# Fused DLRM tower: exact fp32 picking of team 1's first row blocks, one-hot split between Vector and Scalar engines, and a reordered tail of transposes, dots and MLP sums

A Trainium2 kernel in raw Bass, reviewed for correctness before it was run.

## The reference

~~~python
import numpy as np
import jax
import jax.numpy as jnp
def _softmax(x, axis=-1):
    return jax.nn.softmax(x, axis=axis)
def _gelu(x):
    return jax.nn.gelu(x, approximate=True)
def _silu(x):
    return jax.nn.silu(x)
def _sigmoid(x):
    return jax.nn.sigmoid(x)
def _layernorm(x, axis=-1, eps=1e-05):
    m = jnp.mean(x, axis=axis, keepdims=True)
    v = jnp.var(x, axis=axis, keepdims=True)
    return (x - m) / jnp.sqrt(v + eps)
def _scatter_add(tgt, idx, src, axis=0):
    return tgt.at[idx].add(src)
def _segment_sum(src, seg, n):
    return jax.ops.segment_sum(src, seg, n)
kernel_name = 'mk_dlrm_tower_d1_rec_r8_de08eb'
def setup_inputs(seed: int=0):
    np.random.seed(seed)
    _w = jnp.asarray
    def _rec_inputs():
        import jax
        import jax.numpy as jnp
        _tk = jax.random.key(seed)
        dense_ctx = jax.random.normal(jax.random.fold_in(_tk, 190), (512, 16), jnp.float32)
        ids = jnp.stack([jax.random.randint(jax.random.fold_in(_tk, 200 + f), (512,), 0, v, jnp.int32) for f, v in enumerate([1000, 1250, 1250, 125000, 12500, 1000, 12500, 12500, 12500, 12500, 1250, 1000, 1000, 1000, 1250, 12500, 1250, 1250, 1250, 12500, 12500, 1000, 1000, 1000, 1250, 1250, 1000, 1000, 1000, 1250, 1250, 1250])], axis=1)
        tbl_0 = 0.05 * jax.random.normal(jax.random.fold_in(_tk, 500 + 0), (1000, 128), jnp.float32)
        tbl_1 = 0.05 * jax.random.normal(jax.random.fold_in(_tk, 500 + 1), (1250, 128), jnp.float32)
        tbl_2 = 0.05 * jax.random.normal(jax.random.fold_in(_tk, 500 + 2), (1250, 128), jnp.float32)
        tbl_3 = 0.05 * jax.random.normal(jax.random.fold_in(_tk, 500 + 3), (125000, 128), jnp.float32)
        tbl_4 = 0.05 * jax.random.normal(jax.random.fold_in(_tk, 500 + 4), (12500, 128), jnp.float32)
        tbl_5 = 0.05 * jax.random.normal(jax.random.fold_in(_tk, 500 + 5), (1000, 128), jnp.float32)
        tbl_6 = 0.05 * jax.random.normal(jax.random.fold_in(_tk, 500 + 6), (12500, 128), jnp.float32)
        tbl_7 = 0.05 * jax.random.normal(jax.random.fold_in(_tk, 500 + 7), (12500, 128), jnp.float32)
        tbl_8 = 0.05 * jax.random.normal(jax.random.fold_in(_tk, 500 + 8), (12500, 128), jnp.float32)
        tbl_9 = 0.05 * jax.random.normal(jax.random.fold_in(_tk, 500 + 9), (12500, 128), jnp.float32)
        tbl_10 = 0.05 * jax.random.normal(jax.random.fold_in(_tk, 500 + 10), (1250, 128), jnp.float32)
        tbl_11 = 0.05 * jax.random.normal(jax.random.fold_in(_tk, 500 + 11), (1000, 128), jnp.float32)
        tbl_12 = 0.05 * jax.random.normal(jax.random.fold_in(_tk, 500 + 12), (1000, 128), jnp.float32)
        tbl_13 = 0.05 * jax.random.normal(jax.random.fold_in(_tk, 500 + 13), (1000, 128), jnp.float32)
        tbl_14 = 0.05 * jax.random.normal(jax.random.fold_in(_tk, 500 + 14), (1250, 128), jnp.float32)
        tbl_15 = 0.05 * jax.random.normal(jax.random.fold_in(_tk, 500 + 15), (12500, 128), jnp.float32)
        tbl_16 = 0.05 * jax.random.normal(jax.random.fold_in(_tk, 500 + 16), (1250, 128), jnp.float32)
        tbl_17 = 0.05 * jax.random.normal(jax.random.fold_in(_tk, 500 + 17), (1250, 128), jnp.float32)
        tbl_18 = 0.05 * jax.random.normal(jax.random.fold_in(_tk, 500 + 18), (1250, 128), jnp.float32)
        tbl_19 = 0.05 * jax.random.normal(jax.random.fold_in(_tk, 500 + 19), (12500, 128), jnp.float32)
        tbl_20 = 0.05 * jax.random.normal(jax.random.fold_in(_tk, 500 + 20), (12500, 128), jnp.float32)
        tbl_21 = 0.05 * jax.random.normal(jax.random.fold_in(_tk, 500 + 21), (1000, 128), jnp.float32)
        tbl_22 = 0.05 * jax.random.normal(jax.random.fold_in(_tk, 500 + 22), (1000, 128), jnp.float32)
        tbl_23 = 0.05 * jax.random.normal(jax.random.fold_in(_tk, 500 + 23), (1000, 128), jnp.float32)
        tbl_24 = 0.05 * jax.random.normal(jax.random.fold_in(_tk, 500 + 24), (1250, 128), jnp.float32)
        tbl_25 = 0.05 * jax.random.normal(jax.random.fold_in(_tk, 500 + 25), (1250, 128), jnp.float32)
        tbl_26 = 0.05 * jax.random.normal(jax.random.fold_in(_tk, 500 + 26), (1000, 128), jnp.float32)
        tbl_27 = 0.05 * jax.random.normal(jax.random.fold_in(_tk, 500 + 27), (1000, 128), jnp.float32)
        tbl_28 = 0.05 * jax.random.normal(jax.random.fold_in(_tk, 500 + 28), (1000, 128), jnp.float32)
        tbl_29 = 0.05 * jax.random.normal(jax.random.fold_in(_tk, 500 + 29), (1250, 128), jnp.float32)
        tbl_30 = 0.05 * jax.random.normal(jax.random.fold_in(_tk, 500 + 30), (1250, 128), jnp.float32)
        tbl_31 = 0.05 * jax.random.normal(jax.random.fold_in(_tk, 500 + 31), (1250, 128), jnp.float32)
        _rk = jax.random.fold_in(_tk, 7)
        W_top1 = 0.0441942 * jax.random.normal(jax.random.fold_in(_tk, 801), (512, 512), jnp.float32)
        W_top2 = 0.0441942 * jax.random.normal(jax.random.fold_in(_tk, 802), (512, 256), jnp.float32)
        W_top3 = 0.0625 * jax.random.normal(jax.random.fold_in(_tk, 803), (256, 1), jnp.float32)
        b_top1 = jnp.zeros((512,), jnp.float32)
        b_top2 = jnp.zeros((256,), jnp.float32)
        return (dense_ctx, ids, tbl_0, tbl_1, tbl_2, tbl_3, tbl_4, tbl_5, tbl_6, tbl_7, tbl_8, tbl_9, tbl_10, tbl_11, tbl_12, tbl_13, tbl_14, tbl_15, tbl_16, tbl_17, tbl_18, tbl_19, tbl_20, tbl_21, tbl_22, tbl_23, tbl_24, tbl_25, tbl_26, tbl_27, tbl_28, tbl_29, tbl_30, tbl_31, W_top1, b_top1, W_top2, b_top2, W_top3)
    dense_ctx, ids, tbl_0, tbl_1, tbl_2, tbl_3, tbl_4, tbl_5, tbl_6, tbl_7, tbl_8, tbl_9, tbl_10, tbl_11, tbl_12, tbl_13, tbl_14, tbl_15, tbl_16, tbl_17, tbl_18, tbl_19, tbl_20, tbl_21, tbl_22, tbl_23, tbl_24, tbl_25, tbl_26, tbl_27, tbl_28, tbl_29, tbl_30, tbl_31, W_top1, b_top1, W_top2, b_top2, W_top3 = _rec_inputs()
    def _L0_rec_setup():
        import jax, jax.numpy as jnp
        import numpy as np
        N_FEATS = 32
        EMBED_D = 128
        BATCH = 2048
        SELF_INTERACTION = False
        key = jax.random.key(seed)
        x = jax.random.normal(key, (BATCH, N_FEATS, EMBED_D), dtype=jnp.float32)
        return {'x': x}
    _L0_rec_all = _L0_rec_setup()
    _L0_rec_in = {k: v for k, v in _L0_rec_all.items() if k in ()}
    del _L0_rec_all
    return {'dense_ctx': dense_ctx, 'ids': ids, 'tbl_0': tbl_0, 'tbl_1': tbl_1, 'tbl_2': tbl_2, 'tbl_3': tbl_3, 'tbl_4': tbl_4, 'tbl_5': tbl_5, 'tbl_6': tbl_6, 'tbl_7': tbl_7, 'tbl_8': tbl_8, 'tbl_9': tbl_9, 'tbl_10': tbl_10, 'tbl_11': tbl_11, 'tbl_12': tbl_12, 'tbl_13': tbl_13, 'tbl_14': tbl_14, 'tbl_15': tbl_15, 'tbl_16': tbl_16, 'tbl_17': tbl_17, 'tbl_18': tbl_18, 'tbl_19': tbl_19, 'tbl_20': tbl_20, 'tbl_21': tbl_21, 'tbl_22': tbl_22, 'tbl_23': tbl_23, 'tbl_24': tbl_24, 'tbl_25': tbl_25, 'tbl_26': tbl_26, 'tbl_27': tbl_27, 'tbl_28': tbl_28, 'tbl_29': tbl_29, 'tbl_30': tbl_30, 'tbl_31': tbl_31, 'W_top1': W_top1, 'b_top1': b_top1, 'W_top2': W_top2, 'b_top2': b_top2, 'W_top3': W_top3}
def reference(dense_ctx, ids, tbl_0, tbl_1, tbl_2, tbl_3, tbl_4, tbl_5, tbl_6, tbl_7, tbl_8, tbl_9, tbl_10, tbl_11, tbl_12, tbl_13, tbl_14, tbl_15, tbl_16, tbl_17, tbl_18, tbl_19, tbl_20, tbl_21, tbl_22, tbl_23, tbl_24, tbl_25, tbl_26, tbl_27, tbl_28, tbl_29, tbl_30, tbl_31, W_top1, b_top1, W_top2, b_top2, W_top3):
    import jax
    import jax.numpy as jnp
    def _L0_rec_ref(x):
        import jax, jax.numpy as jnp
        import numpy as np
        N_FEATS = 32
        EMBED_D = 128
        BATCH = 2048
        SELF_INTERACTION = False
        B, N, D = x.shape
        dot = jnp.einsum('bnd,bmd->bnm', x, x)
        k = 0 if SELF_INTERACTION else 1
        iu, ju = jnp.triu_indices(N, k=k)
        flat = dot[:, iu, ju]
        return flat
    e = jnp.stack([tbl_0[ids[:, 0]], tbl_1[ids[:, 1]], tbl_2[ids[:, 2]], tbl_3[ids[:, 3]], tbl_4[ids[:, 4]], tbl_5[ids[:, 5]], tbl_6[ids[:, 6]], tbl_7[ids[:, 7]], tbl_8[ids[:, 8]], tbl_9[ids[:, 9]], tbl_10[ids[:, 10]], tbl_11[ids[:, 11]], tbl_12[ids[:, 12]], tbl_13[ids[:, 13]], tbl_14[ids[:, 14]], tbl_15[ids[:, 15]], tbl_16[ids[:, 16]], tbl_17[ids[:, 17]], tbl_18[ids[:, 18]], tbl_19[ids[:, 19]], tbl_20[ids[:, 20]], tbl_21[ids[:, 21]], tbl_22[ids[:, 22]], tbl_23[ids[:, 23]], tbl_24[ids[:, 24]], tbl_25[ids[:, 25]], tbl_26[ids[:, 26]], tbl_27[ids[:, 27]], tbl_28[ids[:, 28]], tbl_29[ids[:, 29]], tbl_30[ids[:, 30]], tbl_31[ids[:, 31]]], axis=1)
    z = _L0_rec_ref(e)
    z = z.reshape(z.shape[0], -1)
    h = jnp.concatenate([z, dense_ctx], axis=1)
    h = jnp.maximum(h @ W_top1 + b_top1, 0.0)
    h = jnp.maximum(h @ W_top2 + b_top2, 0.0)
    y = h @ W_top3
    return y
_drawn_inputs = setup_inputs
def setup_inputs(seed=0):
    import zlib
    import numpy as np
    out = dict(_drawn_inputs(seed))
    spreads = {'b_top1': (0.0, 0.1), 'b_top2': (0.0, 0.1)}
    factors = {}
    for name, (base, spread) in spreads.items():
        noise = np.random.default_rng([zlib.crc32(name.encode()), seed]).standard_normal(out[name].shape)
        drawn = base * np.exp(spread * noise) if base else spread * noise
        out[name] = jnp.asarray(drawn.astype(out[name].dtype))
    for name, factor in factors.items():
        out[name] = (out[name] * factor).astype(out[name].dtype)
    return out
~~~

## The kernel before

This version passed the check below.

~~~python
import concourse.bass as bass
from concourse import mybir
from contextlib import ExitStack
P = 128
B, F, D = 512, 32, 128
ROWS = [1000, 1250, 1250, 125000, 12500, 1000, 12500, 12500, 12500, 12500, 1250, 1000, 1000, 1000,
        1250, 12500, 1250, 1250, 1250, 12500, 12500, 1000, 1000, 1000, 1250, 1250, 1000, 1000,
        1000, 1250, 1250, 1250]
PICK = 15
PICKED = sorted(range(F), key=lambda f: (ROWS[f], f))[:PICK]
GATHERED = [f for f in range(F) if f not in PICKED]
SLOTS = GATHERED + PICKED
GF = len(GATHERED)
KR = [-(-ROWS[f] // P) for f in PICKED]
KRMAX = max(KR)
CHUNK0 = [sum(KR[:t]) for t in range(PICK + 1)]
STEPS = sorted(set(KR))
TEAMS = [[0]] + [[t, t + 1] for t in range(1, PICK, 2)]
NT = len(TEAMS)
KT = [KR[team[0]] for team in TEAMS]
assert PICK % 2 and all(KR[t] == KT[g] for g, team in enumerate(TEAMS) for t in team)
STEP0 = [sum(KT[:g]) for g in range(NT + 1)]
PIECE = 4
PIECES0 = KR[0] // PIECE
PLAIN = 6
LOW_CUT = [4, 4, 2]
def cut(k, sizes):
    at = [0]
    while at[-1] < k:
        at.append(min(k, at[-1] + sizes[min(len(at), len(sizes)) - 1]))
    return list(zip(at[:-1], at[1:]))
LOWS = [[(PLAIN, KT[0])]] + [cut(k, LOW_CUT) for k in KT[1:]]
LOW0 = [sum(len(p) * len(team) for p, team in zip(LOWS[:g], TEAMS[:g])) for g in range(NT + 1)]
BY_ACT = [0, 4, 3, 3, 3, 3, 4, 3]
ACT0 = [sum(BY_ACT[:g]) for g in range(NT + 1)]
DVE0 = [STEP0[g] - ACT0[g] for g in range(NT + 1)]
ACT_K0 = [KT[g] - BY_ACT[g] if g < 4 else 0 for g in range(NT)]
DVE_K0 = [0 if g < 4 else BY_ACT[g] for g in range(NT)]
SPLIT = 6
GRP, BLK = 64, 128
GROUPS, BLOCKS = B // GRP, B // BLK
TB, SUB = 4, 32
MORE = GF - 4 * TB
BANKS = 1 + BLK // SUB
NB = BLOCKS * BANKS
TILES = [TB if k % BANKS else MORE for k in range(NB)]
TILE0 = [sum(TILES[:k]) for k in range(NB + 1)]
TURNED = PICK - 1
HELD, IDS_HELD, HOT, NARROW, ROWS_HELD = 2, 3, 8, 7, 7
WARM = 2
def pace(c):
    blocks = min(51 * c // 20 - 20, CHUNK0[PICK])
    return blocks if blocks < KT[0] else (blocks + KT[0]) // 2
CTX = 16
PAIR_K = 16
PC = F * PAIR_K // P
H1, H2 = 512, 256
N1, N2 = H1 // P, H2 // P
PARTS = [(0, 2), (2, 3), (3, 4)]
def build(nc, row_ids, pick_ids, tables, lone, picked, context, w1, w2, small, y):
    f32, f32r, i32, i16 = mybir.dt.float32, mybir.dt.float32r, mybir.dt.int32, mybir.dt.int16
    ALU = mybir.AluOpType
    ACT = mybir.ActivationFunctionType
    ctx = ExitStack()
    with ctx:
        def sb(name, shape, dt):
            return ctx.enter_context(nc.sbuf_tensor(name, shape, dt))
        def pb(name):
            return ctx.enter_context(nc.psum_tensor(name, [P, B], f32))
        def sem(name):
            return ctx.enter_context(nc.semaphore(name))
        ident = sb("ident", [P, P], f32)
        id_sb = sb("id_sb", [P, 2, TILE0[NB]], i32)
        row_no = sb("row_no", [P, TILE0[NB]], i32)
        rows = sb("rows", [P, ROWS_HELD, TB, D], f32)
        emb = sb("emb", [P, B, F], f32)
        own_row_i = sb("own_row_i", [P, len(STEPS), KRMAX], i32)
        own_row = sb("own_row", [P, len(STEPS), KRMAX], f32)
        pick_id = sb("pick_id", [P, IDS_HELD * 2 * B], i16)
        pick_ids_of = pick_id[:, :].rearrange("p (g t b) -> p g t b", g=IDS_HELD, t=2)
        home = sb("home", [P, HELD * 2 * KRMAX * D], f32)
        table = home[:, :].rearrange("p (g t n) -> p g t n", g=HELD, t=2)
        high = sb("high", [P, HELD, 2, KRMAX * D], f32r)
        low = sb("low", [P, HELD, 2, KRMAX * D], f32r)
        onehot = sb("onehot", [P, HOT, 2, B], f32r)
        late = sb("late", [P, NARROW * B], f32)
        narrow = late[:, :].bitcast(mybir.dt.float16).rearrange("p (n t b) -> p n t b", n=NARROW, t=2)
        dot_sb = home[:, 0:2 * 2 * F * (BLK // 4)].rearrange("p (i c g) -> p i c g", i=2, c=2 * F)
        pairs = sb("pairs", [P, BLOCKS, 4, PC, BLK // 4], f32)
        w1_sb = sb("w1_sb", [P, PC, H1], f32)
        w2_sb = pick_id[:, 0:2 * N1 * H2].bitcast(f32).rearrange("p (n h) -> p n h", n=N1)
        small_sb = sb("small_sb", [P, N1 + 2 * N2], f32)
        h1 = late[:, 0:N1 * B].rearrange("p (n b) -> p n b", n=N1)
        h2 = late[:, N1 * B:(N1 + N2) * B].rearrange("p (n b) -> p n b", n=N2)
        y_row = late[0:1, (N1 + N2) * B:(N1 + N2 + 1) * B]
        b1 = small_sb[:, 0:N1]
        b2 = small_sb[:, N1:N1 + N2]
        w3 = small_sb[:, N1 + N2:N1 + 2 * N2]
        turn_ps = [pb(f"turn_ps{i}") for i in range(2)]
        free_ps = [pb(f"free_ps{i}") for i in range(2)]
        two_ps = [ctx.enter_context(nc.psum_tensor(f"two_ps{i}", [P, 2, B], f32)) for i in range(2)]
        pick_ps = [two_ps[(NT - 1) % 2][:, i, :] for i in range(2)]
        dot_ps = [free_ps, [two_ps[NT % 2][:, i, :] for i in range(2)]]
        h1_ps = [[pick_ps[r % 2][:, BLK * n:BLK * (n + 1)] for n in range(N1)] for r in range(BLOCKS - 1)]
        h1_ps += [[bank[:, 0:BLK] for bank in (turn_ps[0], turn_ps[1], dot_ps[0][1], dot_ps[1][0])]]
        h2_ps = [[dot_ps[0][0][:, 2 * BLK * n:2 * BLK * (n + 1)] for n in range(N2)],
                 [pick_ps[1][:, BLK * n:BLK * (n + 1)] for n in range(N2)],
                 [bank[:, 0:BLK] for bank in (dot_ps[1][1], dot_ps[0][0])]]
        y_ps = [pick_ps[0][0:1, 0:2 * BLK], pick_ps[0][0:1, 2 * BLK:3 * BLK], pick_ps[1][0:1, 0:BLK]]
        last_dot_ps = [dot_ps[1][1], dot_ps[0][1]]
        LAST = BLOCKS - 1
        dot_out = [nc.dram_tensor(f"dot_out{r}", (4, F * (F + 1), BLK // 4), f32).ap() for r in range(BLOCKS)]
        row_ids_in = sem("row_ids_in")
        pick_ids_in = [sem(f"pick_ids_in{g}") for g in range(NT)]
        piece_in = [sem(f"piece_in{j}") for j in range(PIECES0)]
        table_in = [sem(f"table_in{t}") for t in range(PICK)]
        context_in = sem("context_in")
        weights_in = sem("weights_in")
        rows_in = [sem(f"rows_in{i}") for i in range(ROWS_HELD)]
        late_rows_in = sem("late_rows_in")
        stored = sem("stored")
        ident_ready = sem("ident_ready")
        own_rows_made = sem("own_rows_made")
        own_row_ready = sem("own_row_ready")
        row_no_ready = sem("row_no_ready")
        high_ready = sem("high_ready")
        low_ready = sem("low_ready")
        onehot_dve = sem("onehot_dve")
        narrow_ready = sem("narrow_ready")
        onehot_act = sem("onehot_act")
        picked_done = sem("picked_done")
        picked_first = sem("picked_first")
        pick_emb_ready = sem("pick_emb_ready")
        pick_emb_dve = sem("pick_emb_dve")
        turned = sem("turned")
        emb_ready = sem("emb_ready")
        last_emb_dve = sem("last_emb_dve")
        dots = sem("dots")
        dots_act = sem("dots_act")
        dots_dve = sem("dots_dve")
        dots_stored = [sem(f"dots_stored{r}") for r in range(BLOCKS)]
        pairs_in = [sem(f"pairs_in{r}") for r in range(BLOCKS)]
        h1_done = sem("h1_done")
        h1_act = sem("h1_act")
        h1_dve = sem("h1_dve")
        h2_done = sem("h2_done")
        h2_act = sem("h2_act")
        h2_dve = sem("h2_dve")
        y_done = sem("y_done")
        y_copied = sem("y_copied")
        def width(t):
            return KR[t] * D
        def ids_load(queue, g):
            team = TEAMS[g]
            queue.dma_start(pick_ids_of[:, g % IDS_HELD, 0:len(team), :], pick_ids[:, team[0]:team[-1] + 1, :]
                            ).then_inc(pick_ids_in[g], 16)
        def samples(part):
            r0, r1 = PARTS[part]
            return slice(BLK * r0, BLK * r1)
        def dot_cols(r):
            return F if r == LAST else 2 * F
        def copy_dots(copy, grp, j):
            at, c = GRP // 4 * (grp % 2) + GRP // 8 * j, dot_cols(grp // 2)
            return copy(dot_sb[:, grp // 2 % 2, 0:c, at:at + GRP // 8],
                        dot_ps[grp % 2][j][:, 0:GRP // 8 * c].rearrange("p (g c) -> p c g", c=c))
        def dots_store(queue, r, s):
            at = F * (s % 2) if r < LAST else 0
            queue.dma_start(dot_out[r][s, 0:F * F, :].rearrange("(a j) g -> a j g", j=F),
                            dot_sb[32 * s:32 * s + 32, r % 2, at:at + F, :]
                            ).then_inc(dots_stored[r], 16)
        def pairs_load(queue, r, q):
            skewed = dot_out[r].rearrange("s (a x) g -> a s x g", x=F + 1)
            queue.dma_start(pairs[32 * q:32 * q + 32, r, :, :, :].rearrange("a s c g -> a s (c g)"),
                            skewed[:, :, 1 + PC * q:1 + PC * (q + 1), :].rearrange("a s c g -> a s (c g)")
                            ).then_inc(pairs_in[r], 16)
        def y_out(copy, r0, r1, sums):
            return copy(y_row[:, BLK * r0:BLK * r1].rearrange("p (r g s) -> p r s g", r=r1 - r0, s=4),
                        sums.rearrange("p (r s g) -> p r s g", r=r1 - r0, s=4))
        def copy_last_emb(copy, half):
            b0 = B - SUB + SUB // 2 * half
            return copy(emb[:, b0:b0 + SUB // 2, 0:4 * TB],
                        turn_ps[(NB - 1 + half) % 2][:, 0:2 * P].rearrange("p (b f) -> p b f", f=4 * TB))
        def copy_last_dots(copy, half):
            at = BLK // 4 - GRP // 8 + GRP // 16 * half
            return copy(dot_sb[:, LAST % 2, 0:F, at:at + GRP // 16],
                        last_dot_ps[half][:, 0:GRP // 16 * F].rearrange("p (g c) -> p c g", c=F))
        block = ctx.enter_context(nc.Block())
        @block.sync
        def _(sp):
            def table_load(g, i):
                t = TEAMS[g][i]
                if g >= HELD:
                    sp.wait_ge(low_ready, LOW0[g - HELD + 1])
                if g == HELD:
                    sp.wait_ge(picked_done, PLAIN)
                sp.dma_start(table[:, g % HELD, i, 0:width(t)],
                             picked[P * CHUNK0[t]:P * CHUNK0[t + 1], :].rearrange("(p k) d -> p (k d)", k=KR[t])
                             ).then_inc(table_in[t], 16)
            sp.dma_start(id_sb[:, :, :], row_ids).then_inc(row_ids_in, 16)
            first = picked[0:P * KR[0], :].rearrange("(p k) d -> p (k d)", k=KR[0])
            n = PIECE * D
            for j in range(PIECES0):
                sp.dma_start(table[:, 0, 0, n * j:n * (j + 1)], first[:, n * j:n * (j + 1)]).then_inc(piece_in[j], 16)
            ids_load(sp, 1)
            table_load(1, 0)
            table_load(1, 1)
            for g in range(2, NT):
                if g >= IDS_HELD:
                    sp.wait_ge(onehot_dve, DVE0[g - IDS_HELD + 1])
                    if ACT0[g - IDS_HELD + 1]:
                        sp.wait_ge(narrow_ready, ACT0[g - IDS_HELD + 1])
                ids_load(sp, g)
                table_load(g, 0)
                table_load(g, 1)
            for r in range(BLOCKS):
                sp.dma_start(dot_out[r][:, F * F:F * F + CTX, :], context[r]).then_inc(context_in, 16)
            sp.dma_start(small_sb[:, :], small).then_inc(weights_in, 16)
            for c in (0, 2):
                sp.dma_start(w1_sb[:, c:c + 2, :], w1[:, c:c + 2, :]).then_inc(weights_in, 16)
            sp.wait_ge(onehot_dve, DVE0[NT])
            sp.wait_ge(narrow_ready, ACT0[NT])
            sp.dma_start(w2_sb[:, :, :], w2.rearrange("(c p) n -> p c n", p=P)).then_inc(weights_in, 16)
            sp.wait_ge(context_in, 16 * BLOCKS)
            def block_out(r):
                sp.wait_ge(dots_act, 2 * r + 2 + (r == LAST))
                sp.wait_ge(dots_dve, 2 * r + 2)
                for s in mine(r):
                    dots_store(sp, r, s)
            def block_in(r):
                sp.wait_ge(dots_stored[r], 64)
                for q in mine(r):
                    pairs_load(sp, r, q)
            def mine(r):
                return range(4 if r == 2 else 2)
            block_out(0)
            block_in(0)
            block_out(1)
            block_in(1)
            block_out(2)
            block_in(2)
            block_out(LAST)
            block_in(LAST)
            sp.wait_ge(y_copied, 3)
            sp.dma_start(y.rearrange("b o -> o b"), y_row[:, :]).then_inc(stored, 16)
            sp.wait_ge(stored, 16)
        @block.gpsimd
        def _(pool):
            for i, k in enumerate(STEPS):
                pool.iota(own_row_i[:, i, 0:k], [[1, k]], base=0, channel_multiplier=k).then_inc(own_rows_made, 1)
            pool.memset(ident[:, :], 0.0).then_inc(ident_ready, 1)
            pool.wait_ge(ident_ready, 1)
            pool.affine_select(out=ident[:, :], in_=ident[:, :], compare_op=ALU.not_equal, fill=1.0,
                               base=0, pattern=[[-1, P]], channel_multiplier=1).then_inc(ident_ready, 1)
            pool.wait_ge(row_ids_in, 16)
            for k in range(NB):
                if k == 1:
                    pool.wait_ge(row_no_ready, 1)
                if k >= ROWS_HELD:
                    pool.wait_ge(turned, k - ROWS_HELD + 1)
                for i in range(TILES[k]):
                    c = TILE0[k] + i
                    if pace(c) > 0:
                        pool.wait_ge(picked_done, pace(c))
                    one_table = k % BANKS == 0
                    pool.indirect_dma_start(
                        rows[:, k % ROWS_HELD, i, :], None, lone if one_table else tables,
                        bass.IndirectOffsetOnAxis(ap=id_sb[:, 0, c:c + 1] if one_table else row_no[:, c:c + 1], axis=0)
                    ).then_inc(late_rows_in if k == NB - 1 and i >= TB // 2 else rows_in[k % ROWS_HELD], 16)
        @block.vector
        def _(dve):
            def split_low(g, i, k0, k1):
                cols = slice(D * k0, D * k1)
                dve.tensor_tensor(low[:, g % HELD, i, cols], table[:, g % HELD, i, cols], high[:, g % HELD, i, cols],
                                  ALU.subtract).then_inc(low_ready, 1)
            def make_onehots(g, k0, k1):
                n = len(TEAMS[g])
                for k in range(k0, k1):
                    c = STEP0[g] + k
                    if c >= HOT:
                        dve.wait_ge(picked_done, c - HOT + 1)
                    dve.tensor_scalar(onehot[:, c % HOT, 0:n, :], pick_ids_of[:, g % IDS_HELD, 0:n, :],
                                      own_row[:, STEPS.index(KT[g]), k:k + 1], None,
                                      ALU.is_equal).then_inc(onehot_dve, 1)
            def make_narrow(g):
                n = len(TEAMS[g])
                for j in range(BY_ACT[g]):
                    k, at = ACT_K0[g] + j, ACT0[g] + j
                    if at >= NARROW:
                        dve.wait_ge(onehot_act, at - NARROW + 1)
                    dve.tensor_scalar(narrow[:, at % NARROW, 0:n, :], pick_ids_of[:, g % IDS_HELD, 0:n, :],
                                      own_row[:, STEPS.index(KT[g]), k:k + 1], None,
                                      ALU.is_equal).then_inc(narrow_ready, 1)
            def relu(out, sums, bias, n):
                return dve.tensor_scalar(out, sums, bias[:, n:n + 1], 0.0, ALU.add, ALU.max)
            def dots_out(grp):
                dve.wait_ge(dots, 2 * grp + 2)
                if grp >= 4:
                    dve.wait_ge(dots_stored[grp // 2 - 2], 64)
                copy_dots(dve.tensor_copy, grp, 1).then_inc(dots_dve, 1)
            dve.wait_ge(own_rows_made, len(STEPS))
            for i, k in enumerate(STEPS):
                dve.tensor_copy(own_row[:, i, 0:k], own_row_i[:, i, 0:k]).then_inc(own_row_ready, 1)
            dve.wait_ge(row_ids_in, 16)
            dve.tensor_tensor(row_no[:, :], id_sb[:, 0, :], id_sb[:, 1, :].bitcast(f32), ALU.add).then_inc(row_no_ready, 1)
            dve.wait_ge(own_row_ready, len(STEPS))
            dve.wait_ge(pick_ids_in[0], 16)
            make_onehots(0, 0, KT[0])
            dve.wait_ge(high_ready, 1)
            split_low(0, 0, PLAIN, KT[0])
            dve.wait_ge(pick_ids_in[1], 16)
            make_onehots(1, 0, 1)
            dve.wait_ge(high_ready, 2)
            split_low(1, 0, 0, 4)
            make_onehots(1, 1, 2)
            dve.wait_ge(high_ready, 3)
            split_low(1, 1, 0, 4)
            make_narrow(1)
            for i in range(2):
                make_onehots(1, 2 + i, 3 + i)
                split_low(1, i, 4, KT[1])
            dve.wait_ge(pick_ids_in[2], 16)
            make_narrow(2)
            for g in range(2, NT):
                if g < NT - 1:
                    dve.wait_ge(pick_ids_in[g + 1], 16)
                    make_narrow(g + 1)
                if g >= HELD:
                    dve.wait_ge(picked_done, STEP0[g - HELD + 1])
                own = KT[g] - BY_ACT[g]
                pieces = [(i, k0, k1) for k0, k1 in LOWS[g] for i in range(2)]
                n, made = len(pieces) - 1, 0
                for j, (i, k0, k1) in enumerate(pieces):
                    upto = own * j // n
                    if k0 == 0:
                        dve.wait_ge(high_ready, TEAMS[g][i] + 1)
                    split_low(g, i, k0, k1)
                    make_onehots(g, DVE_K0[g] + made, DVE_K0[g] + upto)
                    made = upto
            dve.wait_ge(pick_emb_ready, NT + 1)
            dve.tensor_copy(emb[:, BLK:B, F - 1], pick_ps[1][:, BLK:B]).then_inc(pick_emb_dve, 1)
            def relu1(r):
                dve.wait_ge(h1_done, r + 1)
                for n in range(N1):
                    last = relu(h1[:, n, BLK * r:BLK * (r + 1)], h1_ps[r][n], b1, n)
                last.then_inc(h1_dve, 1)
            for grp in range(GROUPS - 2):
                dots_out(grp)
            relu1(0)
            relu1(1)
            dots_out(GROUPS - 2)
            dve.wait_ge(turned, NB + 1)
            copy_last_emb(dve.tensor_copy, 1).then_inc(last_emb_dve, 1)
            dve.wait_ge(dots, 2 * GROUPS)
            copy_last_dots(dve.tensor_copy, 0).then_inc(dots_dve, 1)
            relu1(2)
            for part in (0, 1):
                dve.wait_ge(h2_done, part + 1)
                for n in range(N2):
                    last = relu(h2[:, n, samples(part)], h2_ps[part][n], b2, n)
                last.then_inc(h2_dve, 1)
            for n in (1, 3):
                dve.wait_ge(h1_done, BLOCKS + n)
                relu(h1[:, n, samples(2)], h1_ps[LAST][n], b1, n).then_inc(h1_dve, 1)
            dve.wait_ge(h2_done, 4)
            relu(h2[:, 1, samples(2)], h2_ps[2][1], b2, 1).then_inc(h2_dve, 1)
            dve.wait_ge(y_done, 2)
            y_out(dve.tensor_copy, 2, 3, y_ps[1]).then_inc(y_copied, 1)
        @block.scalar
        def _(act):
            def copy(out, in_):
                return act.activation(out, in_, ACT.Copy)
            def relu(out, sums, bias, n):
                return act.activation(out, sums, ACT.Relu, bias=bias[:, n:n + 1])
            def split_high(g, i):
                t = TEAMS[g][i]
                act.wait_ge(table_in[t], 16)
                if g >= HELD:
                    act.wait_ge(picked_done, STEP0[g - HELD + 1])
                copy(high[:, g % HELD, i, 0:width(t)], table[:, g % HELD, i, 0:width(t)]).then_inc(high_ready, 1)
            def make_onehots(g):
                act.wait_ge(narrow_ready, ACT0[g + 1])
                n0, nt = 0, len(TEAMS[g])
                while n0 < BY_ACT[g]:
                    c, at = STEP0[g] + ACT_K0[g] + n0, ACT0[g] + n0
                    n = min(BY_ACT[g] - n0, HOT - c % HOT, NARROW - at % NARROW, 2 if g == 1 else NARROW)
                    if c + n > HOT:
                        act.wait_ge(picked_done, c + n - HOT)
                    act.activation(onehot[:, c % HOT:c % HOT + n, 0:nt, :], narrow[:, at % NARROW:at % NARROW + n, 0:nt, :],
                                   ACT.Copy).then_inc(onehot_act, n)
                    n0 += n
            def pick_out(g):
                t0, n = TEAMS[g][0], len(TEAMS[g])
                act.wait_ge(picked_done, STEP0[g + 1])
                copy(emb[:, :, GF + t0:GF + t0 + n],
                     two_ps[g % 2][:, 0:n, :].rearrange("p t b -> p b t")).then_inc(pick_emb_ready, 1)
            def emb_out(k):
                act.wait_ge(turned, k + 1)
                r, u = divmod(k, BANKS)
                if u == 0:
                    out = emb[:, BLK * r:BLK * (r + 1), 4 * TB:GF]
                    in_ = turn_ps[k % 2][:, 0:MORE * P].rearrange("p (f b) -> p b f", f=MORE)
                else:
                    b0 = BLK * r + SUB * (u - 1)
                    out = emb[:, b0:b0 + SUB, 0:4 * TB].rearrange("p b (i f) -> p i b f", i=TB)
                    in_ = turn_ps[k % 2][:, :].rearrange("p (i b f) -> p i b f", i=TB, f=4)
                copy(out, in_).then_inc(emb_ready, 1)
            def dots_out(grp):
                act.wait_ge(dots, 2 * grp + 1)
                if grp >= 4:
                    act.wait_ge(dots_stored[grp // 2 - 2], 64)
                copy_dots(copy, grp, 0).then_inc(dots_act, 1)
            ids_load(act, 0)
            act.wait_ge(piece_in[PIECES0 - 1], 16)
            copy(high[:, 0, 0, PLAIN * D:width(0)], table[:, 0, 0, PLAIN * D:width(0)]).then_inc(high_ready, 1)
            split_high(1, 0)
            split_high(1, 1)
            make_onehots(1)
            for g in range(1, NT):
                if g + 1 < NT:
                    split_high(g + 1, 0)
                    split_high(g + 1, 1)
                if g >= 2:
                    emb_out(2 * g - 4)
                pick_out(g - 1)
                if g + 1 < NT:
                    make_onehots(g + 1)
                if g >= 2:
                    emb_out(2 * g - 3)
            act.wait_ge(picked_first, 1)
            copy(emb[:, :, F - 2], pick_ps[0]).then_inc(pick_emb_ready, 1)
            act.wait_ge(picked_done, STEP0[NT])
            copy(emb[:, 0:BLK, F - 1], pick_ps[1][:, 0:BLK]).then_inc(pick_emb_ready, 1)
            emb_out(2 * NT - 4)
            def half_out(r):
                act.wait_ge(dots_act, 2 * r + 2)
                act.wait_ge(dots_dve, 2 * r + 2)
                for s in (2, 3):
                    dots_store(act, r, s)
            def half_in(r):
                act.wait_ge(dots_stored[r], 64)
                for q in (2, 3):
                    pairs_load(act, r, q)
            emb_out(TURNED - 1)
            dots_out(0)
            dots_out(1)
            half_out(0)
            dots_out(2)
            emb_out(TURNED)
            dots_out(3)
            half_in(0)
            for k in range(TURNED + 1, NB - 5):
                emb_out(k)
            half_out(1)
            dots_out(4)
            emb_out(NB - 5)
            emb_out(NB - 4)
            dots_out(5)
            half_in(1)
            dots_out(6)
            emb_out(NB - 3)
            emb_out(NB - 2)
            dots_out(7)
            act.wait_ge(turned, NB)
            copy_last_emb(copy, 0).then_inc(emb_ready, 1)
            act.wait_ge(dots, 2 * GROUPS + 1)
            copy_last_dots(copy, 1).then_inc(dots_act, 1)
            act.wait_ge(dots_dve, GROUPS)
            act.wait_ge(dots_act, GROUPS + 1)
            for s in (2, 3):
                dots_store(act, LAST, s)
            act.wait_ge(dots_stored[LAST], 64)
            for q in (2, 3):
                pairs_load(act, LAST, q)
            for n in (0, 2):
                act.wait_ge(h1_done, BLOCKS + n)
                relu(h1[:, n, samples(2)], h1_ps[LAST][n], b1, n).then_inc(h1_act, 1)
            act.wait_ge(y_done, 1)
            y_out(copy, 0, 2, y_ps[0]).then_inc(y_copied, 1)
            act.wait_ge(h2_done, 3)
            relu(h2[:, 0, samples(2)], h2_ps[2][0], b2, 0).then_inc(h2_act, 1)
            act.wait_ge(y_done, 3)
            y_out(copy, 3, 4, y_ps[2]).then_inc(y_copied, 1)
        @block.tensor
        def _(pe):
            def step_waits(g, k):
                for j, (first, _) in enumerate(LOWS[g]):
                    if k == first:
                        pe.wait_ge(low_ready, LOW0[g] + len(TEAMS[g]) * (j + 1))
                if 0 <= k - ACT_K0[g] < BY_ACT[g]:
                    pe.wait_ge(onehot_act, ACT0[g] + k - ACT_K0[g] + 1)
                else:
                    pe.wait_ge(onehot_dve, DVE0[g] + k - DVE_K0[g] + 1)
            def row_block(g, i, k):
                rows_of, hot = slice(D * k, D * (k + 1)), onehot[:, (STEP0[g] + k) % HOT, i, :]
                out = two_ps[g % 2][:, i, :]
                if g == 0 and k < PLAIN:
                    if k % PIECE == 0:
                        pe.wait_ge(piece_in[k // PIECE], 16)
                    return pe.matmul(out, table[:, 0, 0, rows_of], hot.bitcast(f32), start=(k == 0), stop=False)
                pe.matmul(out, high[:, g % HELD, i, rows_of], hot, start=(k == 0), stop=False)
                return pe.matmul(out, low[:, g % HELD, i, rows_of], hot, start=False, stop=(k == KT[g] - 1))
            def pick(g, k0, k1):
                for k in range(k0, k1):
                    step_waits(g, k)
                    for i in range(len(TEAMS[g])):
                        last = row_block(g, i, k)
                    last.then_inc(picked_done, 1)
            def turn(k):
                pe.wait_ge(rows_in[k % ROWS_HELD], 16 * sum(TILES[k % ROWS_HELD:k + 1:ROWS_HELD]))
                if k >= 2:
                    pe.wait_ge(emb_ready, k - 1)
                for i in range(TILES[k]):
                    last = pe.transpose(turn_ps[k % 2][:, i * P:(i + 1) * P], rows[:, k % ROWS_HELD, i, :], ident[:, :])
                last.then_inc(turned, 1)
            def last_turn(half):
                k = NB - 1
                if half:
                    pe.wait_ge(late_rows_in, 16 * TB // 2)
                else:
                    pe.wait_ge(rows_in[k % ROWS_HELD], 16 * (sum(TILES[k % ROWS_HELD:k + 1:ROWS_HELD]) - TB // 2))
                pe.wait_ge(emb_ready, k - 1 + half)
                for i in range(2):
                    last = pe.transpose(turn_ps[(k + half) % 2][:, i * P:(i + 1) * P],
                                        rows[:, k % ROWS_HELD, 2 * half + i, :], ident[:, :])
                last.then_inc(turned, 1)
            def dot(grp, j):
                r, half = divmod(2 * grp + j, BANKS - 1)
                pe.wait_ge(emb_ready, BANKS * r + half + 2)
                if grp >= 2:
                    if j == 0:
                        pe.wait_ge(dots_act, grp - 1)
                    else:
                        pe.wait_ge(dots_dve, grp - 1)
                b0 = GRP * grp + GRP // 2 * j
                if r == LAST:
                    dot_singles(dot_ps[grp % 2][j], b0, GRP // 2)
                else:
                    dot_pairs(dot_ps[grp % 2][j], b0, GRP // 4)
            def dot_pairs(bank, b0, n):
                for i in range(n):
                    g, h = divmod(i, 2)
                    e = emb[:, b0 + 2 * i:b0 + 2 * i + 2, :].rearrange("p b f -> p (b f)")
                    out = bank[64 * h:64 * h + 64, 64 * g:64 * g + 64]
                    last = pe.matmul(out, e, e, start=True, stop=True, tile_position=(0, 64 * h))
                last.then_inc(dots, 1)
            def dot_singles(bank, b0, n):
                for i in range(n):
                    g, s = divmod(i, 4)
                    e = emb[:, b0 + i, :]
                    last = pe.matmul(bank[32 * s:32 * s + 32, 32 * g:32 * g + 32], e, e, start=True, stop=True,
                                     tile_position=(0, 32 * s))
                last.then_inc(dots, 1)
            def last_dot(half):
                if half:
                    pe.wait_ge(last_emb_dve, 1)
                    pe.wait_ge(dots_dve, GROUPS - 1)
                else:
                    pe.wait_ge(emb_ready, NB)
                    pe.wait_ge(dots_dve, GROUPS - 2)
                dot_singles(last_dot_ps[half], B - SUB + SUB // 2 * half, GRP // 4)
            def dot_group(grp):
                dot(grp, 0)
                dot(grp, 1)
            def sum1(r, n):
                for c in range(PC):
                    last = pe.matmul(h1_ps[r][n], w1_sb[:, c, n * P:(n + 1) * P], pairs[:, r:r + 1, :, c, :],
                                     start=(c == 0), stop=(c == PC - 1))
                return last
            def layer1(r):
                pe.wait_ge(pairs_in[r], 64)
                for n in range(N1):
                    last = sum1(r, n)
                last.then_inc(h1_done, 1)
            def sum2(part, n, c):
                return pe.matmul(h2_ps[part][n], w2_sb[:, c, n * P:(n + 1) * P], h1[:, c, samples(part)],
                                 start=(c == 0), stop=(c == N1 - 1))
            def sum3(part):
                for c in range(N2):
                    last = pe.matmul(y_ps[part], w3[:, c:c + 1], h2[:, c, samples(part)],
                                     start=(c == 0), stop=(c == N2 - 1))
                return last
            pe.wait_ge(ident_ready, 2)
            for i in range(WARM):
                pe.matmul(turn_ps[1][:, 0:3 * P], ident[:, :], ident[:, :].unsqueeze(1).broadcast_to([P, 3, P]),
                          start=True, stop=True)
            pick(0, 0, KT[0])
            for g in range(1, NT - 1):
                if g >= 2:
                    pe.wait_ge(pick_emb_ready, g - 1)
                pick(g, 0, KT[g] // 2)
                if g >= 2:
                    turn(2 * g - 3)
                pick(g, KT[g] // 2, KT[g])
                turn(2 * g - 2)
            g = NT - 1
            pe.wait_ge(pick_emb_ready, g - 1)
            pick(g, 0, KT[g] // 2)
            turn(2 * g - 3)
            pick(g, KT[g] // 2, SPLIT)
            for k in range(SPLIT, KT[g]):
                step_waits(g, k)
                last = row_block(g, 0, k)
            last.then_inc(picked_first, 1)
            for k in range(SPLIT, KT[g]):
                row_block(g, 1, k).then_inc(picked_done, 1)
            turn(2 * g - 2)
            turn(TURNED - 1)
            pe.wait_ge(pick_emb_ready, NT + 1)
            dot_group(0)
            dot_group(1)
            pe.wait_ge(pick_emb_dve, 1)
            dot_group(2)
            turn(TURNED)
            dot_group(3)
            for k in range(TURNED + 1, NB - 5):
                turn(k)
            dot_group(4)
            turn(NB - 5)
            turn(NB - 4)
            dot_group(5)
            dot(6, 0)
            pe.wait_ge(weights_in, 64)
            layer1(0)
            layer1(1)
            turn(NB - 3)
            turn(NB - 2)
            dot(6, 1)
            dot(7, 0)
            last_turn(0)
            pe.wait_ge(pairs_in[2], 64)
            pe.wait_ge(h1_dve, 1)
            sum1(2, 0)
            last_dot(0)
            last_turn(1)
            sum1(2, 1)
            last_dot(1)
            sum1(2, 2)
            sum1(2, 3).then_inc(h1_done, 1)
            pe.wait_ge(h1_dve, 2)
            pe.wait_ge(dots_act, GROUPS - 1)
            for n in range(N2):
                for c in range(N1):
                    last = sum2(0, n, c)
            last.then_inc(h2_done, 1)
            pe.wait_ge(h1_dve, 3)
            for n in range(N2):
                for c in range(N1):
                    last = sum2(1, n, c)
            last.then_inc(h2_done, 1)
            pe.wait_ge(pairs_in[LAST], 64)
            pe.wait_ge(emb_ready, NB)
            pe.wait_ge(dots_dve, GROUPS)
            pe.wait_ge(dots_act, GROUPS + 1)
            for n in range(N1):
                sum1(LAST, n).then_inc(h1_done, 1)
            pe.wait_ge(h2_dve, 2)
            sum3(0).then_inc(y_done, 1)
            for c in range(N1):
                if c % 2:
                    pe.wait_ge(h1_dve, BLOCKS + c // 2)
                else:
                    pe.wait_ge(h1_act, 1 + c // 2)
                for n in range(N2):
                    last = sum2(2, n, c)
                    if c == N1 - 1:
                        last.then_inc(h2_done, 1)
            pe.wait_ge(y_copied, 1)
            sum3(1).then_inc(y_done, 1)
            pe.wait_ge(h2_act, 1)
            pe.wait_ge(h2_dve, 3)
            sum3(2).then_inc(y_done, 1)
def layout(inputs):
    import numpy as np
    ids = np.asarray(inputs["ids"])
    tbl = [np.asarray(inputs[f"tbl_{f}"]) for f in range(F)]
    start = np.cumsum([0] + [ROWS[f] for f in GATHERED])[:GF].astype(np.float32)
    def by_gather(a):
        tiles = []
        for r in range(BLOCKS):
            of = a[BLK * r:BLK * (r + 1)]
            tiles += [of[:, f] for f in range(4 * TB, GF)]
            tiles += [of[SUB * u:SUB * (u + 1), 4 * i:4 * i + 4].reshape(P) for u in range(BLK // SUB) for i in range(TB)]
        tiles[-TB:] = [of[BLK - SUB + 8 * i:BLK - SUB + 8 * i + 8, 0:4 * TB].reshape(P) for i in range(TB)]
        return np.stack(tiles, axis=1)
    starts = by_gather(np.broadcast_to(start, (B, GF)))
    row_ids = np.stack([by_gather(ids[:, GATHERED]), starts.view(ids.dtype)], axis=1)
    order = np.arange(B).reshape(BLOCKS, BLK // 4, 4).transpose(0, 2, 1).reshape(B)
    context = np.asarray(inputs["dense_ctx"])[order].T.reshape(CTX, BLOCKS, 4, BLK // 4).transpose(1, 2, 0, 3)
    w_top1 = np.asarray(inputs["W_top1"])
    place = np.zeros((F, F), np.int64)
    iu, ju = np.triu_indices(F, k=1)
    place[iu, ju] = place[ju, iu] = np.arange(len(iu))
    w1 = np.zeros((F, PAIR_K, H1), w_top1.dtype)
    for a in range(F - 1):
        for k in range(PAIR_K):
            i, j = divmod((F + 1) * a + k + 1, F)
            w1[a, k] = w_top1[place[SLOTS[i], SLOTS[j]]]
    w1[F - 1] = w_top1[len(iu):]
    small = np.concatenate([np.asarray(inputs["b_top1"]).reshape(N1, P).T,
                            np.asarray(inputs["b_top2"]).reshape(N2, P).T,
                            np.asarray(inputs["W_top3"]).reshape(N2, P).T], axis=1)
    return {
        "row_ids": np.ascontiguousarray(row_ids),
        "pick_ids": np.ascontiguousarray(np.broadcast_to(
            np.ascontiguousarray(ids[:, PICKED].T).view(np.int16)[:, ::2], (P, PICK, B))),
        "tables": np.concatenate([tbl[f] for f in GATHERED[:4 * TB]]),
        "lone": tbl[GATHERED[4 * TB]],
        "picked": np.concatenate([np.pad(tbl[f], ((0, P * k - ROWS[f]), (0, 0))) for f, k in zip(PICKED, KR)]),
        "context": np.ascontiguousarray(context),
        "w1": np.ascontiguousarray(w1.reshape(F, 4, PC, H1).transpose(1, 0, 2, 3).reshape(P, PC, H1)),
        "w2": np.asarray(inputs["W_top2"]),
        "small": np.ascontiguousarray(small),
    }
def kernel(**inputs):
    import concourse.bacc as bacc
    from concourse.bass_utils import run_bass_kernel_spmd
    nc = bacc.Bacc("TRN2", target_bir_lowering=False, num_devices=1)
    arrays = layout(inputs)
    aps = [nc.dram_tensor(n, a.shape, mybir.dt.from_np(a.dtype), kind="ExternalInput").ap()
           for n, a in arrays.items()]
    y = nc.dram_tensor("y", (B, 1), mybir.dt.float32, kind="ExternalOutput").ap()
    build(nc, *aps, y)
    return run_bass_kernel_spmd(nc, [arrays], core_ids=[0]).results[0]["y"]
~~~

## The change

The change shortens the start of the one-hot embedding pick by multiplying the first two row blocks of team 1 straight from the fp32 table, as team 0 already does, so that PE need not wait for the high/low split there. The Scalar-made one-hots of teams 4 to 7 move to each team's last steps, so the Vector engine feeds PE first. In the tail, the last transposes, the last dots, layer 1 of block 2 and layer 2 of the first half are interleaved differently so that PE has independent work while the Scalar and Vector engines evacuate PSUM.

~~~diff
--- before.py
+++ after.py
@@ -21,22 +21,22 @@
 assert PICK % 2 and all(KR[t] == KT[g] for g, team in enumerate(TEAMS) for t in team)
 STEP0 = [sum(KT[:g]) for g in range(NT + 1)]
 PIECE = 4
 PIECES0 = KR[0] // PIECE
-PLAIN = 6
+PLAIN = [6, 2] + [0] * (NT - 2)
 LOW_CUT = [4, 4, 2]
 def cut(k, sizes):
     at = [0]
     while at[-1] < k:
         at.append(min(k, at[-1] + sizes[min(len(at), len(sizes)) - 1]))
     return list(zip(at[:-1], at[1:]))
-LOWS = [[(PLAIN, KT[0])]] + [cut(k, LOW_CUT) for k in KT[1:]]
+LOWS = [[(PLAIN[0], KT[0])], [(PLAIN[1], 4), (4, KT[1])]] + [cut(k, LOW_CUT) for k in KT[2:]]
 LOW0 = [sum(len(p) * len(team) for p, team in zip(LOWS[:g], TEAMS[:g])) for g in range(NT + 1)]
 BY_ACT = [0, 4, 3, 3, 3, 3, 4, 3]
 ACT0 = [sum(BY_ACT[:g]) for g in range(NT + 1)]
 DVE0 = [STEP0[g] - ACT0[g] for g in range(NT + 1)]
-ACT_K0 = [KT[g] - BY_ACT[g] if g < 4 else 0 for g in range(NT)]
-DVE_K0 = [0 if g < 4 else BY_ACT[g] for g in range(NT)]
+ACT_K0 = [KT[g] - BY_ACT[g] for g in range(NT)]
+DVE_K0 = [0] * NT
 SPLIT = 6
 GRP, BLK = 64, 128
 GROUPS, BLOCKS = B // GRP, B // BLK
 TB, SUB = 4, 32
@@ -190,10 +190,10 @@
             def table_load(g, i):
                 t = TEAMS[g][i]
                 if g >= HELD:
                     sp.wait_ge(low_ready, LOW0[g - HELD + 1])
-                if g == HELD:
-                    sp.wait_ge(picked_done, PLAIN)
+                    if PLAIN[g - HELD]:
+                        sp.wait_ge(picked_done, STEP0[g - HELD] + PLAIN[g - HELD])
                 sp.dma_start(table[:, g % HELD, i, 0:width(t)],
                              picked[P * CHUNK0[t]:P * CHUNK0[t + 1], :].rearrange("(p k) d -> p (k d)", k=KR[t])
                              ).then_inc(table_in[t], 16)
             sp.dma_start(id_sb[:, :, :], row_ids).then_inc(row_ids_in, 16)
@@ -305,20 +305,18 @@
             dve.wait_ge(own_row_ready, len(STEPS))
             dve.wait_ge(pick_ids_in[0], 16)
             make_onehots(0, 0, KT[0])
             dve.wait_ge(high_ready, 1)
-            split_low(0, 0, PLAIN, KT[0])
+            split_low(0, 0, PLAIN[0], KT[0])
             dve.wait_ge(pick_ids_in[1], 16)
-            make_onehots(1, 0, 1)
-            dve.wait_ge(high_ready, 2)
-            split_low(1, 0, 0, 4)
-            make_onehots(1, 1, 2)
-            dve.wait_ge(high_ready, 3)
-            split_low(1, 1, 0, 4)
+            make_onehots(1, 0, 3)
+            for i in range(2):
+                dve.wait_ge(high_ready, 2 + i)
+                split_low(1, i, PLAIN[1], 4)
             make_narrow(1)
-            for i in range(2):
-                make_onehots(1, 2 + i, 3 + i)
-                split_low(1, i, 4, KT[1])
+            split_low(1, 0, 4, KT[1])
+            make_onehots(1, 3, 4)
+            split_low(1, 1, 4, KT[1])
             dve.wait_ge(pick_ids_in[2], 16)
             make_narrow(2)
             for g in range(2, NT):
                 if g < NT - 1:
@@ -347,12 +345,12 @@
                 dots_out(grp)
             relu1(0)
             relu1(1)
             dots_out(GROUPS - 2)
+            dve.wait_ge(dots, 2 * GROUPS)
+            copy_last_dots(dve.tensor_copy, 0).then_inc(dots_dve, 1)
             dve.wait_ge(turned, NB + 1)
             copy_last_emb(dve.tensor_copy, 1).then_inc(last_emb_dve, 1)
-            dve.wait_ge(dots, 2 * GROUPS)
-            copy_last_dots(dve.tensor_copy, 0).then_inc(dots_dve, 1)
             relu1(2)
             for part in (0, 1):
                 dve.wait_ge(h2_done, part + 1)
                 for n in range(N2):
@@ -375,9 +373,10 @@
                 t = TEAMS[g][i]
                 act.wait_ge(table_in[t], 16)
                 if g >= HELD:
                     act.wait_ge(picked_done, STEP0[g - HELD + 1])
-                copy(high[:, g % HELD, i, 0:width(t)], table[:, g % HELD, i, 0:width(t)]).then_inc(high_ready, 1)
+                cols = slice(PLAIN[g] * D, width(t))
+                copy(high[:, g % HELD, i, cols], table[:, g % HELD, i, cols]).then_inc(high_ready, 1)
             def make_onehots(g):
                 act.wait_ge(narrow_ready, ACT0[g + 1])
                 n0, nt = 0, len(TEAMS[g])
                 while n0 < BY_ACT[g]:
@@ -410,9 +409,10 @@
                     act.wait_ge(dots_stored[grp // 2 - 2], 64)
                 copy_dots(copy, grp, 0).then_inc(dots_act, 1)
             ids_load(act, 0)
             act.wait_ge(piece_in[PIECES0 - 1], 16)
-            copy(high[:, 0, 0, PLAIN * D:width(0)], table[:, 0, 0, PLAIN * D:width(0)]).then_inc(high_ready, 1)
+            cols = slice(PLAIN[0] * D, width(0))
+            copy(high[:, 0, 0, cols], table[:, 0, 0, cols]).then_inc(high_ready, 1)
             split_high(1, 0)
             split_high(1, 1)
             make_onehots(1)
             for g in range(1, NT):
@@ -458,11 +458,11 @@
             half_in(1)
             dots_out(6)
             emb_out(NB - 3)
             emb_out(NB - 2)
-            dots_out(7)
             act.wait_ge(turned, NB)
             copy_last_emb(copy, 0).then_inc(emb_ready, 1)
+            dots_out(7)
             act.wait_ge(dots, 2 * GROUPS + 1)
             copy_last_dots(copy, 1).then_inc(dots_act, 1)
             act.wait_ge(dots_dve, GROUPS)
             act.wait_ge(dots_act, GROUPS + 1)
@@ -492,12 +492,14 @@
                     pe.wait_ge(onehot_dve, DVE0[g] + k - DVE_K0[g] + 1)
             def row_block(g, i, k):
                 rows_of, hot = slice(D * k, D * (k + 1)), onehot[:, (STEP0[g] + k) % HOT, i, :]
                 out = two_ps[g % 2][:, i, :]
-                if g == 0 and k < PLAIN:
-                    if k % PIECE == 0:
+                if k < PLAIN[g]:
+                    if g == 0 and k % PIECE == 0:
                         pe.wait_ge(piece_in[k // PIECE], 16)
-                    return pe.matmul(out, table[:, 0, 0, rows_of], hot.bitcast(f32), start=(k == 0), stop=False)
+                    elif g and k == 0:
+                        pe.wait_ge(table_in[TEAMS[g][i]], 16)
+                    return pe.matmul(out, table[:, g % HELD, i, rows_of], hot.bitcast(f32), start=(k == 0), stop=False)
                 pe.matmul(out, high[:, g % HELD, i, rows_of], hot, start=(k == 0), stop=False)
                 return pe.matmul(out, low[:, g % HELD, i, rows_of], hot, start=False, stop=(k == KT[g] - 1))
             def pick(g, k0, k1):
                 for k in range(k0, k1):
@@ -620,29 +622,31 @@
             dot_group(5)
             dot(6, 0)
             pe.wait_ge(weights_in, 64)
             layer1(0)
-            layer1(1)
+            pe.wait_ge(pairs_in[1], 64)
+            sum1(1, 0)
+            sum1(1, 1)
             turn(NB - 3)
+            sum1(1, 2)
+            sum1(1, 3).then_inc(h1_done, 1)
             turn(NB - 2)
             dot(6, 1)
+            last_turn(0)
             dot(7, 0)
-            last_turn(0)
-            pe.wait_ge(pairs_in[2], 64)
-            pe.wait_ge(h1_dve, 1)
-            sum1(2, 0)
+            pe.wait_ge(h1_dve, 2)
+            pe.wait_ge(dots_act, GROUPS - 1)
+            sum2(0, 0, 0)
+            sum2(0, 0, 1)
             last_dot(0)
             last_turn(1)
-            sum1(2, 1)
+            sum2(0, 0, 2)
+            sum2(0, 0, 3)
             last_dot(1)
-            sum1(2, 2)
-            sum1(2, 3).then_inc(h1_done, 1)
-            pe.wait_ge(h1_dve, 2)
-            pe.wait_ge(dots_act, GROUPS - 1)
-            for n in range(N2):
-                for c in range(N1):
-                    last = sum2(0, n, c)
+            for c in range(N1):
+                last = sum2(0, 1, c)
             last.then_inc(h2_done, 1)
+            layer1(2)
             pe.wait_ge(h1_dve, 3)
             for n in range(N2):
                 for c in range(N1):
                     last = sum2(1, n, c)
~~~

## The check

The check is the build for the chip, then a run in the instruction-level simulator with its race detector on. The run must end, and the outputs must be finite and agree with the reference within bounds. The ways it can end:

A. it passes
B. a data race: two accesses to the same memory (SBUF, PSUM or DRAM) that nothing orders, a PSUM bank conflict among them
C. a semaphore race: a wait that different increments can meet, or an increment or clear that is not ordered with a wait and can change what the wait sees
D. deadlock or hang: instructions wait on each other for ever, whether the build finds the cycle, the simulator stops, or the run times out
E. NaN or inf turns up in an output or on the way
F. wrong values: finite, but they differ from the reference by more than the check allows
G. a read of memory that was never written or still holds another tile's data, or an access out of bounds
H. the build refuses the kernel: no space, an operand or instruction that the hardware rules do not allow, or a check of the builder such as low-precision accumulation
I. the chip stops the program with an error

## The review, before the run

Constants: KT = [8,8,8,8,8,8,10,10], STEP0 = [0,8,16,24,32,40,48,58,68], LOW0 = [0,1,5,9,13,17,21,27,33], ACT0 = [0,0,4,7,10,13,16,20,23], DVE0 = [0,8,12,17,22,27,32,38,45], ACT_K0 = [8,4,5,5,5,5,6,7].

**Deadlock through the one-hot ring (highest risk).** Scalar one-hots now sit at each team's end, so `act.wait_ge(picked_done, c + n - HOT)` asks for more.
- Team 4: c=37, n=3, waits for 32. PE finishes team 3 with `emb_out(1)` and `pick_out(1)`, both earlier in Scalar order.
- Team 5: batches of 1 and 2 wait for 38 and 40, so team 4 must be complete. Its `turn(5)` needs `emb_ready` 4, which `emb_out(3)` gives one trip earlier.
- Team 6: batches of 2 and 2 wait for 48 and 50. The 50 needs PE inside team 6. `pick_out(4)` comes before this call, `turn(8)` needs only `emb_out(6)`, and steps 48 and 49 use Vector one-hots. `turn(9)` needs `emb_out(7)`, which follows the batch, but PE runs steps 48–52 first.
- Team 7: waits for 58 and 60. Steps 58–62 are Vector-made and precede `turn(11)`, which needs `emb_out(9)`. This closes.
- `make_narrow(g+1)` waits for at most `onehot_act` 3, 6, 9, 13 and 16 for teams 3 to 7. Each is reached by team g-1's batches or earlier, never by team g's.

**Team 1 plain blocks.** PE waits on `table_in[TEAMS[g][i]]` for each half at k=0. High and low columns 0–1 stay unwritten, and k<2 never reads them. Team 3 has PLAIN 0 and fills the slot before reading it. `low_ready` at k=2 must be 3 and at k=4 must be 5; the Vector order (1,0,2–4), (1,1,2–4), (1,0,4–8), (1,1,4–8) gives 2, 3, 4, 5. Reloading slot 1 waits for `low_ready` 5 and `picked_done` 10, so PE's direct reads at steps 8 and 9 have ended. `start=(k == 0)` still opens each bank once.

**Startup on Vector.** `make_onehots(1, 0, 3)` waits for `picked_done` 1 to 3, which are plain team 0 steps. Vector makes 8+4 = 12 = DVE0[2].

**Tail counts.** `dots` still runs 13, 14, 15, 16, 17 for `dot(6,0)`, `dot(6,1)`, `dot(7,0)` and the two last dots. `turned` reaches 20 before `dot(7,0)`. Scalar waits for 20, raises `emb_ready` to 20, then `dots_out(7)` waits for 15; PE supplies that with `emb_ready` 19 and `dots_act` 6. Vector now waits for `dots` 16 before `turned` 21, the same order in which PE issues them. `last_dot(1)` then waits for `last_emb_dve`. No cycle.

**PSUM banks in the tail.**
- free_ps[0]: `sum2(0, 0, ·)` starts after `dots_act` 7, so `dots_out(6)` has read it.
- Its group stays open across `last_dot(0)` and `last_turn(1)`. Those write two_ps[0] bank 1 and turn_ps[0]. The Trainium skill's PSUM page says a start clears bits only in its own bank and quadrants, so the sum survives. The second half's start comes after the first half ends.
- pick_ps[0], for `layer1(2)`: PE has already waited for `h1_dve` 2, so `relu1(0)` is done.
- pick_ps[1], for `sum2(1, ·)`: `relu1(1)` is covered by the same wait.
- turn_ps[1], turn_ps[0] and free_ps[1]: guarded by `emb_ready` 18, `emb_ready` 19 and `dots_dve` 7. For the last block, `emb_ready` 20, `last_emb_dve`, `dots_dve` 8 and `dots_act` 9 cover all four banks.

**Newly concurrent writes.** `dots_out(7)` on Scalar and `copy_last_dots(..., 0)` on Vector are no longer ordered. They write dot_sb columns 16–23 and 24–27 and read different banks. The old code already had such interleaved writes unordered. `copy_last_emb(copy, 0)` writes samples 480–495 while `dot(7, 0)` reads 448–479.

**Other checks.** Each semaphore waited on in the changed places has one incrementing engine or one DMA. `h1` overlays `narrow`, but PE waits for `onehot_act` 23 at team 7's last step. The fp32 operands match in dtype. More blocks are exact fp32, so accuracy does not fall.

Least trust: the second Scalar batch of teams 6 and 7, whose wait lies inside the team being fed. It closes with numbers.

A 90%, B 3%, C 1%, D 3%, E 0.5%, F 1%, G 0.5%, H 1%, I 0%.

Forecast: A

## The result

The version passed the check. It also gave the right result on a Trainium2 chip.

## Which parts matter

Each of these was run through the same check:

- the change without its part at lines 351 to 379 (from `dve.wait_ge(turned, NB + 1)`) of the kernel before: passed the check

## Why

The version passed the simulator check and gave the right result on the chip. The places most likely to break hold by the counts below.

**Scalar one-hots at each team's end.** With `ACT_K0` equal to [8,4,5,5,5,5,6,7], the wait `act.wait_ge(picked_done, c + n - HOT)` reaches into the team being fed for teams 6 and 7.
- Team 6 starts at step 48. Scalar's two batches begin at c = 54 and c = 56 and wait for 48 and 50.
- In Scalar's code order, `pick_out(4)` and `emb_out(6)` come before those batches and `emb_out(7)` comes after.
- PE passes `turn(8)` with `emb_out(6)`, then runs steps 48 to 52 on Vector one-hots. It meets `turn(9)`, which needs `emb_out(7)`, only after that.
- So 50 arrives. A wait of 54 or more would close a cycle.
- Team 7 repeats this: the waits are 58 and 60, and PE does steps 58 to 62 before `turn(11)`.

`DVE_K0` had to become zero together with `ACT_K0`. Left at `BY_ACT` for the later teams, Vector would skip each team's first steps. The wait for `onehot_dve` at k = 0 would then be met by an earlier team's count, over a stale ring slot (not run).

**Plain blocks of team 1.** PE now reads `table` slot 1 directly at steps 8 and 9.
- The arrival is ordered by `pe.wait_ge(table_in[TEAMS[g][i]], 16)`, once for each half.
- The reload for team 3 is ordered by `low_ready` 5 and by `STEP0[g - HELD] + PLAIN[g - HELD]`, which is 10.
- Without `STEP0` the wait would be 2, and SP's earlier waits reach only `picked_done` 6. The DMA could then overwrite rows that PE still reads (not run).
- Vector's `low_ready` order gives 3 and 5, which `step_waits` asks for at k = 2 and k = 4.
- Team 1 does not read the columns of `high` and `low` that it leaves unwritten, because k below 2 takes the plain branch. Team 3 writes all eight of its row blocks in that slot before its own reads.

**Layer 2 moved between the last dots.**
- `sum2(0, 0, 0)` reads h1 of blocks 0 and 1, so it needs `pe.wait_ge(h1_dve, 2)`. The removed wait for 1 would have left `relu1(1)` unordered with that read (not run).
- `pe.wait_ge(dots_act, GROUPS - 1)` shows that Scalar has emptied free_ps[0].
- The sum stays open while `last_dot(0)` and `last_turn(1)` write other banks. The Trainium skill's page "PSUM — Partial Sum Buffer" limits what a starting matmul clears to its own bank and quadrants. The second half of free_ps[0] starts only after the first sum ends.

**Vector's tail order.** Vector now waits for `dots` 16 before `turned` 21. PE raises 16 in `last_dot(0)`, which does not need `last_emb_dve`. Waiting for 17 there would deadlock: `last_dot(1)` waits for `last_emb_dve`, which Vector raises later (not run).

**Newly unordered copies.** `dots_out(7)` writes columns 16 to 23 of `dot_sb`, and Vector's last copy writes 24 to 27, from different banks. Block 1's stores are finished for both engines, because each waited for `dots_stored[1]` in its own `dots_out(6)`.

**What the part run decides.** Leaving out lines 351 to 379 keeps the old Vector tail order and the full-width copy in `split_high`, and that also passed. The new PE and Scalar order therefore passes the check without these two edits. No other part was left out in a run, so their safety rests on the counts above and on the whole version's pass. No timing is shown, so whether the change is faster is open.

## On a chip

A simulator pass leaves open the real timing of engines that share PSUM; the skill's page "PSUM — Partial Sum Buffer" reports collisions on one bank and quadrant as an error with damaged data, while different banks run clean, which is the case that the choice of banks and the waits checked above are meant to arrange. The chip's right result closes the question for that execution, and nothing shown says how many executions were made.

## The review in hindsight

The forecast of A was right. The deciding step was the one-hot ring. The review worked out the batch sizes, found the waits of 48 and 50 for team 6 and 58 and 60 for team 7, and checked that PE reaches those steps before `turn(9)` and `turn(11)`. It then closed the team 1 reload with `picked_done` 10 and the open sum in free_ps[0] bank by bank.

One sentence is wrong: "Each semaphore waited on in the changed places has one incrementing engine or one DMA." The changed code waits on `pairs_in[1]`, which four DMAs raise, two issued by SP and two by Scalar, and `layer1(2)` waits on `pairs_in[2]`, raised by four DMAs from SP. These waits are safe because 64 is the full total of the four, not because there is one source.

A smaller gap is the reuse of `dot_sb` by the last copies. The review compared columns but did not say what ends block 1's stores. Each engine's own `dots_out(6)`, with its wait for `dots_stored[1]`, answers that.

## What to carry to other kernels

When work moves later in a ring, compute each producer's wait and check that the consumer can reach that count before it needs anything the producer does after the wait. When an engine begins to read a staging buffer directly, check that the reload is ordered after that reader too, with the count taken from the start of the whole run when the semaphore is not cleared in between. When several DMAs that can be in flight together raise one semaphore, check that the wait asks for the full sum through all of them that can have been issued on it by then; the skill's page "DMA: Bandwidth & Descriptors" says a smaller count does not tell which bytes have landed.
